# Three-layer compressed field interactions over embeddings, then a three-layer dense top network

A Trainium2 kernel in raw Bass, and a series of changes to it. Each change is traced through the code, then its result is given.

For each of 64 chunks of eight samples, Pool gathers embedding rows and stores them to `x_rows`, and SP loads them into `fields`, `single` and the partner tiles. For each unit DVE multiplies operand tiles into `z`, ACT and DVE split `z` into `z_hi` and `z_lo`, and PE accumulates both against split weights in the PSUM tensors `mix`; one unit of layer 1 stays unsplit in `z_whole`. Finished passes are added, transposed and activated, and the hidden half goes through DRAM to become the next layer's operand, while the direct half is summed into `mixed`. `SCHEDULE` interleaves the layers, 18 units a step, and counting semaphores such as `products_made` and `fields_loaded` order the engines. The opening splits 17 weight pieces through three `raw` buffers, and the closing runs the dense top layers on `mixed`.

## The inputs

The reference program's inputs, by name, type and shape:

~~~text
dense_ctx: float32 [512, 16]
ids: int32 [512, 39]
tbl_0: float32 [12500, 32]
tbl_1: float32 [12500, 32]
tbl_2: float32 [12500, 32]
tbl_3: float32 [1000, 32]
tbl_4: float32 [1250, 32]
tbl_5: float32 [1000, 32]
tbl_6: float32 [125000, 32]
tbl_7: float32 [1000, 32]
tbl_8: float32 [12500, 32]
tbl_9: float32 [12500, 32]
tbl_10: float32 [125000, 32]
tbl_11: float32 [1000, 32]
tbl_12: float32 [125000, 32]
tbl_13: float32 [12500, 32]
tbl_14: float32 [125000, 32]
tbl_15: float32 [12500, 32]
tbl_16: float32 [12500, 32]
tbl_17: float32 [125000, 32]
tbl_18: float32 [1250, 32]
tbl_19: float32 [1250, 32]
tbl_20: float32 [12500, 32]
tbl_21: float32 [125000, 32]
tbl_22: float32 [1000, 32]
tbl_23: float32 [1000, 32]
tbl_24: float32 [1250, 32]
tbl_25: float32 [1250, 32]
tbl_26: float32 [12500, 32]
tbl_27: float32 [1250, 32]
tbl_28: float32 [1000, 32]
tbl_29: float32 [1250, 32]
tbl_30: float32 [1250, 32]
tbl_31: float32 [1000, 32]
tbl_32: float32 [12500, 32]
tbl_33: float32 [12500, 32]
tbl_34: float32 [12500, 32]
tbl_35: float32 [1000, 32]
tbl_36: float32 [1250, 32]
tbl_37: float32 [1000, 32]
tbl_38: float32 [12500, 32]
W_top1: float32 [416, 512]
b_top1: float32 [512]
W_top2: float32 [512, 256]
b_top2: float32 [256]
W_top3: float32 [256, 1]
L0_rec_W0: float32 [1521, 200]
L0_rec_W1: float32 [3900, 200]
L0_rec_W2: float32 [3900, 200]
L0_rec_b0: float32 [200]
L0_rec_b1: float32 [200]
L0_rec_b2: float32 [200]
~~~

## The kernel

This version passes the check below.

~~~python
from contextlib import ExitStack
import concourse.bass as bass
from concourse import mybir
F32 = mybir.dt.float32
F32R = mybir.dt.float32r
I32 = mybir.dt.int32
U32 = mybir.dt.uint32
ALU = mybir.AluOpType
ACT = mybir.ActivationFunctionType
AX = mybir.AxisListType
BATCH, FIELDS, DIM = 512, 39, 32
HIDDEN, MIX = 100, 200
CONTEXT, TOP1, TOP2 = 16, 512, 256
TOP1_ROWS = HIDDEN + CONTEXT // 4
P = 128
GROUPS, FIELD_TILES = 5, 8
LANES, HIDDEN_TILES = 25, 4
ROWS = GROUPS * LANES
CHUNK_BATCH = 8
CHUNK = CHUNK_BATCH * DIM
CHUNKS = BATCH // CHUNK_BATCH
BLOCKS = CHUNK // P
GATHERS = 3
GATHER = FIELDS * CHUNK_BATCH // GATHERS
assert GATHER * GATHERS == FIELDS * CHUNK_BATCH and GATHER <= P
DISTANCES = FIELDS // 2 + 1
TURNS = 3
PARTNER_TILES = (DISTANCES + TURNS - 1) // TURNS
PAIR_ROWS = TURNS * FIELDS
REPEATED = TURNS * PARTNER_TILES - 1
assert FIELDS % 2 == 1 and PAIR_ROWS <= P and FIELDS + REPEATED >= GROUPS * FIELD_TILES
UNIT = 4
TILES_OF_LAYER = [PARTNER_TILES, FIELD_TILES * HIDDEN_TILES, FIELD_TILES * HIDDEN_TILES]
ROWS_OF_LAYER = [PAIR_ROWS, ROWS, ROWS]
UNITS_OF_LAYER = [(tiles + UNIT - 1) // UNIT for tiles in TILES_OF_LAYER]
UNITS_PER_STEP = sum(UNITS_OF_LAYER)
PASSES_PER_STEP = 3
WHOLE = {1: 3}
SPLIT_PER_STEP = UNITS_PER_STEP - len(WHOLE)
SLOTS = 3
ADD, TURN, ACTIVATE = SLOTS, 3, SLOTS + 3
DIRECT_HALVES = [(1,), (1,), (0, 1)]
SUM_BATCH = 4
FINISHED = ACTIVATE + 2 * CHUNK_BATCH // SUM_BATCH
def sums_at(p, distance):
    parts = [(half, b) for half in DIRECT_HALVES[p.layer] for b in range(0, CHUNK_BATCH, SUM_BATCH)]
    k = distance - ACTIVATE - (p.layer < 2)
    return parts[k:k + 1] if k >= 0 else []
LAYER0_AFTER = 5
STEP = [(1, 0, 0, LAYER0_AFTER), (0, 1, 0, UNITS_OF_LAYER[0]), (1, 0, LAYER0_AFTER, UNITS_OF_LAYER[1]),
        (2, -1, 0, UNITS_OF_LAYER[2])]
OPENING = [(0, 0), (0, 1), (1, 0)]
CLOSING = [(1, CHUNKS - 1), (2, CHUNKS - 2), (2, CHUNKS - 1)]
def whole_passes(passes):
    return [(layer, chunk, n) for layer, chunk in passes for n in range(UNITS_OF_LAYER[layer])]
SCHEDULE = whole_passes(OPENING) + [(layer, step + ahead, n) for step in range(1, CHUNKS - 1)
                                    for layer, ahead, first, end in STEP for n in range(first, end)]
SCHEDULE += whole_passes(CLOSING)
POSITION = {unit: k for k, unit in enumerate(SCHEDULE)}
IS_WHOLE = [WHOLE.get(layer) == n for layer, _, n in SCHEDULE]
ORDER = [(layer, chunk) for layer, chunk, n in SCHEDULE if n == UNITS_OF_LAYER[layer] - 1]
NUMBER = {p: n for n, p in enumerate(ORDER)}
LOOP_FIRST = 3
def tiles_in(layer, n):
    return min(UNIT, TILES_OF_LAYER[layer] - UNIT * n)
def bank_of(layer, chunk):
    return {(0, 1): 3, (1, 0): 2, (2, CHUNKS - 1): 3}.get((layer, chunk), layer)
class Pass:
    def __init__(self, layer, chunk, like=None):
        self.layer, self.chunk = layer, chunk
        self.fixed = isinstance(chunk, int)
        self.like = chunk if self.fixed else like
        self.units = UNITS_OF_LAYER[layer]
        self.bank = bank_of(layer, chunk) if self.fixed else layer
    def number(self, back=0):
        if self.fixed:
            return NUMBER[self.layer, self.chunk - back]
        return self.chunk * PASSES_PER_STEP + (NUMBER[self.layer, self.like - back] - self.like * PASSES_PER_STEP)
    def before_in_banks(self):
        if not self.fixed:
            return self.number(back=1) + 1
        start = POSITION[self.layer, self.chunk, 0]
        before = [n + 1 for n, p in enumerate(ORDER) if bank_of(*p) == self.bank and POSITION[(*p, 0)] < start]
        return before[-1] if before else None
    def unit(self, n=0):
        first = POSITION[self.layer, self.like, n]
        return first if self.fixed else self.chunk * UNITS_PER_STEP + (first - self.like * UNITS_PER_STEP)
    def all_units(self):
        return self.unit(self.units - 1) + 1
    def whole(self, n):
        return WHOLE.get(self.layer) == n
    def split(self, n, fixed=False):
        first = IS_WHOLE[:POSITION[self.layer, self.like, n]].count(False)
        return first if self.fixed or fixed else self.chunk * SPLIT_PER_STEP + (first - self.like * SPLIT_PER_STEP)
    def slot(self, n):
        return self.split(n, fixed=True) % SLOTS
    def before_in_slot(self, n):
        unit = POSITION[self.layer, self.like, n]
        same = [u for u in range(unit) if IS_WHOLE[u] == self.whole(n)]
        places = 1 if self.whole(n) else SLOTS
        return None if len(same) < places else self.unit(n) + (same[-places] + 1 - unit)
class Run:
    def __init__(self, p, first, end):
        self.p, self.first, self.end = p, first, end
    def ends_pass(self):
        return self.p is not None and self.end == self.p.units
def all_of(layer, chunk):
    return Run(Pass(layer, chunk), 0, UNITS_OF_LAYER[layer])
def step_runs(c, like):
    passes = {layer: Pass(layer, c + ahead, like + ahead) for layer, ahead, _, _ in STEP}
    return [Run(passes[layer], first, end) for layer, _, first, end in STEP]
class Segment:
    def __init__(self, runs, behind=(), ahead=None, fresh=False, pieces=None):
        self.runs, self.behind, self.ahead = runs, list(behind), ahead
        self.fresh, self.pieces = fresh, pieces or {}
    def timeline(self):
        ends, at = {}, -sum(r.end - r.first for r in self.behind)
        for r in self.behind + self.runs:
            at += r.end - r.first
            if r.ends_pass():
                ends[at - 1] = r.p
        units = [(r.p, n) for r in self.runs for n in range(r.first, r.end)]
        following = units[1:] + [(self.ahead, 0) if self.ahead else (None, 0)]
        steps = [(p, n, q, m) for (p, n), (q, m) in zip(units, following)]
        if not self.ahead:
            steps += [(None, 0, None, 0)] * FINISHED
        for k, (p, n, q, m) in enumerate(steps):
            yield p, n, q, m, {k - e: done for e, done in ends.items() if k > e}, self.pieces.get(k, ())
def run_segments(engine, run):
    first, second, third = [all_of(*p) for p in OPENING]
    opening = [first, Run(None, 0, ACTIVATE - 1), second, third]
    run(Segment(opening, (), Pass(1, 1), fresh=True, pieces=PIECES_AFTER))
    run(Segment(step_runs(1, 1), opening, Pass(1, 2)))
    run(Segment(step_runs(2, 2), step_runs(1, 1), Pass(1, 3)))
    with engine.Fori(LOOP_FIRST, CHUNKS - 1 - (SLOTS - 1), SLOTS) as c:
        for s in range(SLOTS):
            like = LOOP_FIRST + s
            run(Segment(step_runs(c + s, like), step_runs(c + s - 1, like - 1), Pass(1, c + s + 1, like + 1)))
    run(Segment([all_of(*p) for p in CLOSING], step_runs(CHUNKS - 2, CHUNKS - 2)))
PIECES = [(layer, n) for layer in range(3) for n in range(UNITS_OF_LAYER[layer]) if WHOLE.get(layer) != n]
RAWS = 3
PIECES_BEFORE = range(0, 5)
PIECES_AFTER = {1: range(5, 9), 4: range(9, 11), 5: range(11, 13), 7: range(13, 14), 8: range(14, 15),
                9: range(15, 16), 10: range(16, len(PIECES))}
def split_places(layer, n):
    first = UNIT * (n - (n > WHOLE.get(layer, n)))
    return slice(first, first + tiles_in(layer, n))
def tower(nc, table, context_t, ids, table_start, identity, w0, w0_mirror, w1, w2, biases,
          w_top1, b_top1, w_top2, b_top2, w_top3, out):
    with ExitStack() as whole:
        def sb(stack, name, shape, dt=F32):
            return stack.enter_context(nc.sbuf_tensor(name, shape, dt))
        def sem(name):
            return whole.enter_context(nc.semaphore(name))
        x_rows = nc.dram_tensor("x_rows", (CHUNKS, FIELDS + REPEATED, CHUNK), F32, kind="Internal").ap()
        hidden_rows = [nc.dram_tensor(f"hidden_rows{n}", (HIDDEN, CHUNK), F32, kind="Internal").ap() for n in range(2)]
        w = [sb(whole, f"w{layer}_split", [P, TILES_OF_LAYER[layer] - (layer in WHOLE) * UNIT, 2, MIX], F32R)
             for layer in range(3)]
        w_whole = sb(whole, "w_whole", [P, len(WHOLE), UNIT, MIX])
        mixed = sb(whole, "mixed", [P, 4, BATCH])
        bias = sb(whole, "bias", [P, 3, 2])
        top1_bias = sb(whole, "top1_bias", [P, TOP1 // P])
        top2_bias = sb(whole, "top2_bias", [P, TOP2 // P])
        ident = sb(whole, "ident", [P, P])
        all_ids = sb(whole, "all_ids", [P, CHUNKS, GATHERS], I32)
        first_rows = sb(whole, "first_rows", [P, GATHERS], I32)
        rows_now = sb(whole, "rows_now", [P, GATHERS], I32)
        gathered = sb(whole, "gathered", [P, GATHERS, DIM])
        with ExitStack() as main:
            fields = [None] * SLOTS
            fields[1] = sb(main, "fields1", [P, FIELD_TILES, CHUNK])
            hidden1 = sb(main, "hidden1", [P, HIDDEN_TILES, CHUNK])
            fields[0] = sb(main, "fields0", [P, FIELD_TILES, CHUNK])
            single = sb(main, "single", [P, CHUNK])
            partners = sb(main, "partners", [P, PARTNER_TILES - UNIT, CHUNK])
            z = [sb(main, f"z{n}", [P, UNIT, CHUNK]) for n in range(SLOTS)]
            z_hi = [sb(main, f"z_hi{n}", [P, UNIT, CHUNK], F32R) for n in range(SLOTS)]
            z_lo = [sb(main, f"z_lo{n}", [P, UNIT, CHUNK], F32R) for n in range(SLOTS)]
            z_whole = sb(main, "z_whole", [P, UNIT, CHUNK])
            cross = sb(main, "cross", [P, BLOCKS, MIX])
            total = sb(main, "total", [P, BLOCKS, MIX])
            hidden_out = [sb(main, f"hidden_out{n}", [P, CHUNK]) for n in range(2)]
            hidden2 = [sb(main, "hidden2_0", [P, HIDDEN_TILES, CHUNK])]
            with ExitStack() as opening:
                raw = [sb(opening, f"raw{n}", [P, UNIT, MIX]) for n in range(RAWS)]
            mirror = [z[n + 1][:, :, 0:MIX] for n in range(UNITS_OF_LAYER[0])]
            fields[2] = sb(main, "fields2", [P, FIELD_TILES, CHUNK])
            hidden2 += [sb(main, f"hidden2_{n}", [P, HIDDEN_TILES, CHUNK]) for n in (1, 2)]
        closing = whole.enter_context(ExitStack())
        top1 = sb(closing, "top1", [P, 4, TOP1])
        top2 = sb(closing, "top2", [P, TOP1 // P, TOP2])
        top3 = sb(closing, "top3", [P, TOP2 // P])
        t1 = sb(closing, "t1", [P, TOP1 // P, BATCH])
        t2 = sb(closing, "t2", [P, TOP2 // P, BATCH])
        y_row = sb(closing, "y_row", [P, BATCH])
        mix = [whole.enter_context(nc.psum_tensor(f"mix{n}", [P, BLOCKS, 2 * CHUNK], F32)) for n in range(4)]
        raw_loaded = [sem(f"raw_loaded{n}") for n in range(RAWS)]
        mirror_loaded = sem("mirror_loaded")
        w0_folded = sem("w0_folded")
        whole_loaded = sem("whole_loaded")
        w_hi_made = sem("w_hi_made")
        w_lo_made = sem("w_lo_made")
        small_loaded = sem("small_loaded")
        ids_loaded = sem("ids_loaded")
        rows_made = sem("rows_made")
        rows_gathered = sem("rows_gathered")
        rows_stored = sem("rows_stored")
        fields_loaded = sem("fields_loaded")
        pairs_loaded = sem("pairs_loaded")
        products_made = sem("products_made")
        hi_made = sem("hi_made")
        lo_made = sem("lo_made")
        units_mixed = sem("units_mixed")
        cross_copied = sem("cross_copied")
        totals_made = sem("totals_made")
        passes_turned = sem("passes_turned")
        passes_summed = sem("passes_summed")
        hidden_activated = [sem(f"hidden_activated{n}") for n in range(2)]
        hidden_stored = [sem(f"hidden_stored{n}") for n in range(2)]
        hidden_loaded = [sem(f"hidden_loaded{n}") for n in range(2)]
        top1_loaded, top23_loaded = sem("top1_loaded"), sem("top23_loaded")
        t1_mixed, t1_made = sem("t1_mixed"), sem("t1_made")
        t2_mixed, t2_made = sem("t2_mixed"), sem("t2_made")
        y_mixed, y_made, y_stored = sem("y_mixed"), sem("y_made"), sem("y_stored")
        waits_passed = {"sp": sem("sp_waits_passed"), "pool": sem("pool_waits_passed")}
        block = whole.enter_context(nc.Block())
        def wait_alone(engine, name, semaphore, count):
            engine.wait_ge(semaphore, count)
            engine.sem_inc(waits_passed[name], 1)
        def hidden_of(p):
            if p.layer == 1:
                return hidden2[p.like % SLOTS]
            return hidden2[2] if p.fixed and p.chunk == 0 else hidden1
        def partner_tiles(c, like):
            return hidden2[0 if isinstance(c, int) and c == 1 else like % SLOTS], partners
        def unit_area(p, n):
            return slice(0, ROWS_OF_LAYER[p.layer]), slice(0, tiles_in(p.layer, n))
        def turned(p):
            return mix[p.bank][0:HIDDEN, :, 0:CHUNK]
        def t1_bank(m):
            return mix[m // 2][:, m % 2]
        @block.sync
        def _(sp):
            def load_fields(c, like):
                wait_alone(sp, "sp", rows_stored, c * 48 + 48)
                rows = x_rows[bass.ds(c, 1), 0:GROUPS * FIELD_TILES, :].rearrange("c (g i) s -> (c g) (i s)", i=FIELD_TILES)
                sp.dma_start(fields[like % SLOTS][0:ROWS].rearrange("p i s -> p (i s)"),
                             rows.unsqueeze(1).to_broadcast([GROUPS, LANES, FIELD_TILES * CHUNK])
                             ).then_inc(fields_loaded, 16)
                sp.dma_start(single[0:PAIR_ROWS, :],
                             x_rows[bass.ds(c, 1), 0:FIELDS, :].to_broadcast([TURNS, FIELDS, CHUNK])
                             ).then_inc(pairs_loaded, 16)
                for n, tiles in enumerate(partner_tiles(c, like)):
                    count = tiles_in(0, n)
                    first = x_rows[bass.ds(c, 1), UNIT * n:UNIT * n + count, :]
                    source = bass.AP(tensor=first.tensor, offset=first.offset,
                                     ap=[[PARTNER_TILES * CHUNK, TURNS], [CHUNK, FIELDS], [1, count * CHUNK]])
                    sp.dma_start(tiles[0:PAIR_ROWS].rearrange("p i s -> p (i s)"), source).then_inc(pairs_loaded, 16)
            def move_hidden(p, last_user):
                wait_alone(sp, "sp", hidden_activated[p.layer], p.chunk + 1)
                if last_user:
                    wait_alone(sp, "sp", products_made, last_user.all_units())
                if not p.fixed or p.chunk > 0:
                    wait_alone(sp, "sp", hidden_loaded[p.layer], p.chunk * 16)
                sp.dma_start(hidden_rows[p.layer], hidden_out[p.layer][0:HIDDEN, :]).then_inc(hidden_stored[p.layer], 16)
                wait_alone(sp, "sp", hidden_stored[p.layer], p.chunk * 16 + 16)
                rows = hidden_rows[p.layer].rearrange("(l j) s -> l (j s)", j=HIDDEN_TILES)
                sp.dma_start(hidden_of(p)[0:ROWS].rearrange("p j s -> p (j s)"),
                             rows.unsqueeze(0).to_broadcast([GROUPS, LANES, HIDDEN_TILES * CHUNK])
                             ).then_inc(hidden_loaded[p.layer], 16)
            def load_raw(n):
                layer, unit = PIECES[n]
                if n >= RAWS:
                    sp.wait_ge(w_lo_made, n + 1 - RAWS)
                tiles = slice(UNIT * unit, UNIT * unit + tiles_in(layer, unit))
                sp.dma_start(raw[n % RAWS][0:ROWS_OF_LAYER[layer], 0:tiles_in(layer, unit)],
                             (w0, w1, w2)[layer][:, tiles]).then_inc(raw_loaded[n % RAWS], 16)
            for n in range(UNITS_OF_LAYER[0]):
                load_raw(n)
                sp.dma_start(mirror[n][0:PAIR_ROWS, 0:tiles_in(0, n)], w0_mirror[:, UNIT * n:UNIT * n + tiles_in(0, n)]
                             ).then_inc(mirror_loaded, 16)
            load_raw(2)
            for k, layer in enumerate(WHOLE):
                sp.dma_start(w_whole[0:ROWS, k], (w0, w1, w2)[layer][:, UNIT * WHOLE[layer]:UNIT * WHOLE[layer] + UNIT]
                             ).then_inc(whole_loaded, 16)
            for tile, source in [(bias[0:HIDDEN], biases), (top1_bias[:], b_top1), (top2_bias[:], b_top2),
                                 (ident[:], identity), (mixed[HIDDEN:TOP1_ROWS], context_t)]:
                sp.dma_start(tile, source).then_inc(small_loaded, 16)
            for n in range(UNITS_OF_LAYER[0] + 1, 5):
                load_raw(n)
            load_fields(0, 0)
            for n in range(5, 9):
                load_raw(n)
            sp.wait_ge(products_made, UNITS_OF_LAYER[0])
            load_fields(1, 1)
            for n in range(9, 14):
                load_raw(n)
            def run(segment):
                step = segment.runs[0].p
                if step.layer == 1 and segment.ahead:
                    last_user = Pass(1, 0) if step.fixed and step.chunk == 1 else Pass(2, step.chunk - 2, step.like - 2)
                    wait_alone(sp, "sp", products_made, last_user.all_units())
                    load_fields(step.chunk + 1, step.like + 1)
                ended = [r.p for r in segment.behind[-1:] + segment.runs[:-1] if r.ends_pass()]
                for p in ended:
                    if p.layer < 2:
                        move_hidden(p, step if p.layer == 0 and step.layer == 1 else None)
                    if p.fixed and (p.layer, p.chunk) == (0, 0):
                        for n in range(14, len(PIECES)):
                            load_raw(n)
                if segment.pieces:
                    sp.wait_ge(w_lo_made, len(PIECES))
                if not segment.ahead:
                    sp.wait_ge(products_made, step.all_units())
                    sp.dma_start(top1[0:TOP1_ROWS], w_top1).then_inc(top1_loaded, 16)
            run_segments(sp, run)
            sp.wait_ge(y_made, 1)
            sp.dma_start(out, y_row[0:1, :]).then_inc(y_stored, 16)
            sp.wait_ge(y_stored, 16)
        @block.gpsimd
        def _(pool):
            pool.wait_ge(ids_loaded, 32)
            with pool.Fori(0, CHUNKS) as c:
                pool.tensor_tensor(rows_now[0:GATHER, :],
                                   all_ids[0:GATHER, bass.ds(c, 1), :].rearrange("p c q -> p (c q)"),
                                   first_rows[0:GATHER, :], ALU.add).then_inc(rows_made, 1)
                wait_alone(pool, "pool", rows_made, c + 1)
                for q in range(GATHERS):
                    pool.indirect_dma_start(
                        out=gathered[0:GATHER, q, :], out_offset=None, in_=table,
                        in_offset=bass.IndirectOffsetOnAxis(ap=rows_now[0:GATHER, q:q + 1].bitcast(U32), axis=0),
                    ).then_inc(rows_gathered, 16)
                wait_alone(pool, "pool", rows_gathered, c * (16 * GATHERS) + 16 * GATHERS)
                pool.dma_start(x_rows[bass.ds(c, 1), 0:FIELDS, :].rearrange("c f (b d) -> (c f b) d", d=DIM)
                               .rearrange("(q p) d -> p q d", p=GATHER),
                               gathered[0:GATHER]).then_inc(rows_stored, 16)
                whole_gather = GATHER // CHUNK_BATCH
                for q, count in enumerate((whole_gather, REPEATED - whole_gather)):
                    first = FIELDS + whole_gather * q
                    pool.dma_start(x_rows[bass.ds(c, 1), first:first + count, :].rearrange("c f (b d) -> (c f b) d", d=DIM),
                                   gathered[0:count * CHUNK_BATCH, q, :]).then_inc(rows_stored, 16)
                wait_alone(pool, "pool", rows_stored, c * 48 + 48)
        @block.scalar
        def _(act):
            act.dma_start(all_ids[0:GATHER], ids).then_inc(ids_loaded, 16)
            act.dma_start(first_rows[0:GATHER], table_start).then_inc(ids_loaded, 16)
            def split_weights(pieces):
                for n in pieces:
                    layer, unit = PIECES[n]
                    if layer == 0:
                        act.wait_ge(w0_folded, n + 1)
                    else:
                        act.wait_ge(raw_loaded[n % RAWS], 16 * (n // RAWS) + 16)
                    rows = slice(0, ROWS_OF_LAYER[layer])
                    act.activation(w[layer][rows, split_places(layer, unit), 0, :],
                                   raw[n % RAWS][rows, 0:tiles_in(layer, unit)], ACT.Copy).then_inc(w_hi_made, 1)
            def make_hi(p, n):
                act.wait_ge(products_made, p.unit(n) + 1)
                if p.before_in_slot(n) is not None:
                    act.wait_ge(units_mixed, p.before_in_slot(n))
                act.activation(z_hi[p.slot(n)][unit_area(p, n)], z[p.slot(n)][unit_area(p, n)], ACT.Copy
                               ).then_inc(hi_made, 1)
            def copy_cross(p):
                act.wait_ge(units_mixed, p.all_units())
                act.activation(cross[:], mix[p.bank][:, :, MIX:2 * MIX], ACT.Copy).then_inc(cross_copied, 1)
            def activate(p):
                act.wait_ge(passes_turned, p.number() + 1)
                if p.layer < 2:
                    if not p.fixed or p.chunk > 0:
                        act.wait_ge(hidden_stored[p.layer], p.chunk * 16)
                    act.activation(hidden_out[p.layer][0:HIDDEN, :], turned(p)[:, 0], ACT.Relu,
                                   bias=bias[0:HIDDEN, p.layer, 0:1]).then_inc(hidden_activated[p.layer], 1)
            def sum_direct(p, half, first):
                row = 2 + half if p.layer == 2 else p.layer
                for b in range(first, first + SUM_BATCH):
                    columns = turned(p)[:, half, DIM * b:DIM * (b + 1)]
                    last = act.activation(columns, columns, ACT.Relu, bias=bias[0:HIDDEN, p.layer, half:half + 1],
                                          accum_out=mixed[0:HIDDEN, row, bass.ds(p.chunk * CHUNK_BATCH + b, 1)])
                if (half, first + SUM_BATCH) == (1, CHUNK_BATCH):
                    last.then_inc(passes_summed, 1)
            def run(segment):
                for p, n, _, _, ended, pieces in segment.timeline():
                    if ACTIVATE in ended:
                        activate(ended[ACTIVATE])
                    if ADD in ended:
                        copy_cross(ended[ADD])
                    if p and not p.whole(n):
                        make_hi(p, n)
                    for distance in sorted(ended, reverse=True):
                        for half, first in sums_at(ended[distance], distance):
                            sum_direct(ended[distance], half, first)
                    split_weights(pieces)
            split_weights(PIECES_BEFORE)
            act.wait_ge(small_loaded, 16 * 5)
            run_segments(act, run)
            act.wait_ge(products_made, CHUNKS * UNITS_PER_STEP)
            act.dma_start(top2[:], w_top2.rearrange("(k p) n -> p k n", p=P)).then_inc(top23_loaded, 16)
            act.dma_start(top3[:], w_top3).then_inc(top23_loaded, 16)
            for m in range(TOP1 // P):
                act.wait_ge(t1_mixed, m + 1)
                act.activation(t1[:, m], t1_bank(m), ACT.Relu, bias=top1_bias[:, m:m + 1]).then_inc(t1_made, 1)
            for m in range(TOP2 // P):
                act.wait_ge(t2_mixed, m + 1)
                act.activation(t2[:, m], mix[2][:, m], ACT.Relu, bias=top2_bias[:, m:m + 1]).then_inc(t2_made, 1)
            act.wait_ge(y_mixed, 1)
            act.activation(y_row[0:1, :], mix[3][0:1, 0, :], ACT.Copy).then_inc(y_made, 1)
        @block.vector
        def _(dve):
            for n in range(UNITS_OF_LAYER[0]):
                dve.wait_ge(raw_loaded[n], 16)
                dve.wait_ge(mirror_loaded, 16 * UNITS_OF_LAYER[0])
                area = slice(0, PAIR_ROWS), slice(0, tiles_in(0, n))
                dve.tensor_tensor(raw[n][area], raw[n][area], mirror[n][area], ALU.add).then_inc(w0_folded, 1)
            def split_weights(pieces):
                for n in pieces:
                    layer, unit = PIECES[n]
                    rows = slice(0, ROWS_OF_LAYER[layer])
                    split = w[layer][rows, split_places(layer, unit)]
                    dve.wait_ge(w_hi_made, n + 1)
                    dve.tensor_tensor(split[:, :, 1, :], raw[n % RAWS][rows, 0:tiles_in(layer, unit)],
                                      split[:, :, 0, :].bitcast(F32), ALU.subtract).then_inc(w_lo_made, 1)
            def make_products(p, n):
                j, i = divmod(n * UNIT, FIELD_TILES)
                if p.layer == 0:
                    if n == 0:
                        dve.wait_ge(pairs_loaded, p.chunk * 48 + 48)
                        dve.wait_ge(fields_loaded, p.chunk * 16 + 16)
                    factors, other = partner_tiles(p.chunk, p.like)[n][unit_area(p, n)], single[0:PAIR_ROWS, :]
                else:
                    if n == 0:
                        dve.wait_ge(hidden_loaded[p.layer - 1], p.chunk * 16 + 16)
                    factors = fields[p.like % SLOTS][0:ROWS, i:i + UNIT, :]
                    other = hidden_of(Pass(p.layer - 1, p.chunk, p.like))[0:ROWS, j, :]
                if p.whole(n):
                    if p.before_in_slot(n) is not None:
                        dve.wait_ge(units_mixed, p.before_in_slot(n))
                elif not p.fixed or p.split(n) >= SLOTS:
                    dve.wait_ge(lo_made, p.split(n) + 1 - SLOTS)
                place = z_whole if p.whole(n) else z[p.slot(n)]
                rows, tiles = unit_area(p, n)
                dve.tensor_tensor(place[rows, tiles], factors,
                                  other.unsqueeze(1).to_broadcast([rows.stop, tiles.stop, CHUNK]),
                                  ALU.mult).then_inc(products_made, 1)
            def make_lo(p, n):
                dve.wait_ge(hi_made, p.split(n) + 1)
                if p.before_in_slot(n) is not None:
                    dve.wait_ge(units_mixed, p.before_in_slot(n))
                area = unit_area(p, n)
                dve.tensor_tensor(z_lo[p.slot(n)][area], z[p.slot(n)][area], z_hi[p.slot(n)][area].bitcast(F32),
                                  ALU.subtract).then_inc(lo_made, 1)
            def add_cross(p):
                dve.wait_ge(cross_copied, p.number() + 1)
                if not p.fixed or p.number() > 0:
                    dve.wait_ge(passes_turned, p.number())
                dve.tensor_tensor(total[:], mix[p.bank][:, :, 0:MIX], cross[:], ALU.add).then_inc(totals_made, 1)
            def run(segment):
                if segment.fresh:
                    make_products(segment.runs[0].p, 0)
                for p, n, q, m, ended, pieces in segment.timeline():
                    if q:
                        make_products(q, m)
                    if ADD in ended:
                        add_cross(ended[ADD])
                    if p and not p.whole(n):
                        make_lo(p, n)
                    split_weights(pieces)
            split_weights(PIECES_BEFORE)
            run_segments(dve, run)
        @block.tensor
        def _(pe):
            def mix_unit(p, n):
                if n == 0 and p.before_in_banks() is not None:
                    pe.wait_ge(passes_summed, p.before_in_banks())
                if p.fixed and p.chunk == 0 and not p.whole(n):
                    pe.wait_ge(w_lo_made, PIECES.index((p.layer, n)) + 1)
                if p.whole(n):
                    pe.wait_ge(products_made, p.unit(n) + 1)
                    if p.fixed:
                        pe.wait_ge(whole_loaded, 16 * len(WHOLE))
                    for k in range(UNIT):
                        for b in range(BLOCKS):
                            mm = pe.matmul(mix[p.bank][:, b, 0:MIX], z_whole[0:ROWS, k, P * b:P * (b + 1)],
                                           w_whole[0:ROWS, list(WHOLE).index(p.layer), k, :], start=False,
                                           stop=(n == p.units - 1 and k == UNIT - 1), skip_group_check=True)
                    mm.then_inc(units_mixed, 1)
                    return
                rows = slice(0, ROWS_OF_LAYER[p.layer])
                weights = w[p.layer][rows, split_places(p.layer, n)]
                last_tile = tiles_in(p.layer, n) - 1
                for made, part, columns in ((hi_made, z_hi, 2), (lo_made, z_lo, 1)):
                    pe.wait_ge(made, p.split(n) + 1)
                    for k in range(last_tile + 1):
                        for b in range(BLOCKS):
                            mm = pe.matmul(mix[p.bank][:, b, 0:columns * MIX],
                                           part[p.slot(n)][rows, k, P * b:P * (b + 1)],
                                           weights[:, k, 0:columns, :].rearrange("p c n -> p (c n)"),
                                           start=(n == 0 and k == 0 and part is z_hi),
                                           stop=(n == p.units - 1 and k == last_tile and part is z_lo),
                                           skip_group_check=True)
                mm.then_inc(units_mixed, 1)
            def turn(p):
                pe.wait_ge(totals_made, p.number() + 1)
                for b in range(BLOCKS):
                    for half in range(2):
                        last = pe.transpose(turned(p)[:, half, P * b:P * (b + 1)],
                                            total[:, b, HIDDEN * half:HIDDEN * (half + 1)], ident[:])
                last.then_inc(passes_turned, 1)
            def run(segment):
                for p, n, _, _, ended, pieces in segment.timeline():
                    if TURN in ended:
                        turn(ended[TURN])
                    if p:
                        mix_unit(p, n)
            pe.wait_ge(small_loaded, 16 * 5)
            run_segments(pe, run)
            pe.wait_ge(top1_loaded, 16)
            pe.wait_ge(passes_summed, NUMBER[1, CHUNKS - 1] + 1)
            for m in range(TOP1 // P):
                for k in range(2):
                    pe.matmul(t1_bank(m), top1[0:TOP1_ROWS, k, P * m:P * (m + 1)], mixed[0:TOP1_ROWS, k, :],
                              start=(k == 0), stop=False)
            pe.wait_ge(passes_summed, len(ORDER))
            for m in range(TOP1 // P):
                for k in range(2, 4):
                    mm = pe.matmul(t1_bank(m), top1[0:TOP1_ROWS, k, P * m:P * (m + 1)], mixed[0:TOP1_ROWS, k, :],
                                   start=False, stop=(k == 3))
                mm.then_inc(t1_mixed, 1)
            pe.wait_ge(top23_loaded, 16 * 2)
            for m in range(TOP2 // P):
                for k in range(TOP1 // P):
                    if m == 0:
                        pe.wait_ge(t1_made, k + 1)
                    mm = pe.matmul(mix[2][:, m], top2[:, k, P * m:P * (m + 1)], t1[:, k], start=(k == 0),
                                   stop=(k == TOP1 // P - 1))
                mm.then_inc(t2_mixed, 1)
            for k in range(TOP2 // P):
                pe.wait_ge(t2_made, k + 1)
                mm = pe.matmul(mix[3][0:1, 0, :], top3[:, k:k + 1], t2[:, k], start=(k == 0), stop=(k == TOP2 // P - 1))
            mm.then_inc(y_mixed, 1)
def lay_out(inputs):
    import numpy as np
    def given(name):
        return np.asarray(inputs[name])
    tables = [given(f"tbl_{f}") for f in range(FIELDS)]
    starts = np.cumsum([0] + [t.shape[0] for t in tables[:-1]]).astype(np.int32)
    by_row = np.repeat(starts, CHUNK_BATCH).reshape(GATHERS, GATHER)
    by_chunk = given("ids").reshape(CHUNKS, CHUNK_BATCH, FIELDS).transpose(0, 2, 1).reshape(CHUNKS, GATHERS, GATHER)
    arrays = {
        "table": np.concatenate(tables),
        "context_t": np.ascontiguousarray(given("dense_ctx").T.reshape(4, -1, BATCH).transpose(1, 0, 2)),
        "ids": np.ascontiguousarray(by_chunk.transpose(2, 0, 1)),
        "table_start": np.ascontiguousarray(by_row.T),
        "identity": np.eye(P, dtype=np.float32),
    }
    raw = given("L0_rec_W0").reshape(FIELDS, FIELDS, MIX)
    w0 = np.zeros((TURNS, FIELDS, PARTNER_TILES, MIX), raw.dtype)
    w0_mirror = np.zeros_like(w0)
    m = np.arange(FIELDS)
    for distance in range(DISTANCES):
        turn, tile = divmod(distance, PARTNER_TILES)
        partner = (m + distance) % FIELDS
        w0[turn, :, tile] = raw[m, partner]
        if distance:
            w0_mirror[turn, :, tile] = raw[partner, m]
    arrays["w0"], arrays["w0_mirror"] = (a.reshape(PAIR_ROWS, PARTNER_TILES, MIX) for a in (w0, w0_mirror))
    for layer in (1, 2):
        raw = given(f"L0_rec_W{layer}").reshape(FIELDS, HIDDEN, MIX)
        padded = np.zeros((GROUPS * FIELD_TILES, HIDDEN, MIX), raw.dtype)
        padded[:FIELDS] = raw
        tiled = padded.reshape(GROUPS, FIELD_TILES, LANES, HIDDEN_TILES, MIX).transpose(0, 2, 3, 1, 4)
        arrays[f"w{layer}"] = np.ascontiguousarray(tiled.reshape(ROWS, -1, MIX))
    biases = np.stack([given(f"L0_rec_b{n}") for n in range(3)])
    arrays["biases"] = np.ascontiguousarray(biases.reshape(3, 2, HIDDEN).transpose(2, 0, 1))
    raw = given("W_top1")
    of_mixed, of_context = (a.reshape(4, -1, TOP1) for a in (raw[:4 * HIDDEN], raw[4 * HIDDEN:]))
    arrays["w_top1"] = np.ascontiguousarray(np.concatenate([of_mixed, of_context], axis=1).transpose(1, 0, 2))
    arrays["b_top1"] = np.ascontiguousarray(given("b_top1").reshape(TOP1 // P, P).T)
    arrays["w_top2"] = given("W_top2")
    arrays["b_top2"] = np.ascontiguousarray(given("b_top2").reshape(TOP2 // P, P).T)
    arrays["w_top3"] = np.ascontiguousarray(given("W_top3").reshape(TOP2 // P, P).T)
    return arrays
def kernel(**inputs):
    import concourse.bacc as bacc
    from concourse.bass_utils import run_bass_kernel_spmd
    nc = bacc.Bacc("TRN2", target_bir_lowering=False, num_devices=1)
    arrays = lay_out(inputs)
    aps = {name: nc.dram_tensor(name, a.shape, mybir.dt.from_np(a.dtype), kind="ExternalInput").ap()
           for name, a in arrays.items()}
    out = nc.dram_tensor("out", (BATCH, 1), F32, kind="ExternalOutput").ap()
    tower(nc, out=out.rearrange("b one -> one b"), **aps)
    result = run_bass_kernel_spmd(nc, [arrays], core_ids=[0])
    return result.results[0]["out"]
~~~

## The check

Each version is built for the chip and then run in the instruction-level simulator with its race detector on. The run must end, and the outputs must be finite and agree with the reference within bounds. A version can fail by a data race (a PSUM bank conflict among them), a semaphore race, a deadlock, NaN or inf, wrong values, a read of memory that it has not written, or a refusal by the build. The simulator fills memory that was never written with NaN and refuses most reads of bytes that still belong to an earlier tile.

## Change 1, to the kernel above

~~~diff
--- before.py
+++ after.py
@@ -140,8 +140,8 @@
 PIECES = [(layer, n) for layer in range(3) for n in range(UNITS_OF_LAYER[layer]) if WHOLE.get(layer) != n]
 RAWS = 3
 PIECES_BEFORE = range(0, 5)
-PIECES_AFTER = {1: range(5, 9), 4: range(9, 11), 5: range(11, 13), 7: range(13, 14), 8: range(14, 15),
-                9: range(15, 16), 10: range(16, len(PIECES))}
+PIECES_AFTER = {1: range(5, 9), 4: range(9, 11), 5: range(11, 12), 7: range(12, 13), 8: range(13, 14),
+                9: range(14, 15), 10: range(15, 16), 11: range(16, len(PIECES))}
 def split_places(layer, n):
     first = UNIT * (n - (n > WHOLE.get(layer, n)))
     return slice(first, first + tiles_in(layer, n))
@@ -242,11 +242,12 @@
         @block.sync
         def _(sp):
             def load_fields(c, like):
-                wait_alone(sp, "sp", rows_stored, c * 48 + 48)
                 rows = x_rows[bass.ds(c, 1), 0:GROUPS * FIELD_TILES, :].rearrange("c (g i) s -> (c g) (i s)", i=FIELD_TILES)
                 sp.dma_start(fields[like % SLOTS][0:ROWS].rearrange("p i s -> p (i s)"),
                              rows.unsqueeze(1).to_broadcast([GROUPS, LANES, FIELD_TILES * CHUNK])
                              ).then_inc(fields_loaded, 16)
+            def load_pairs(c, like):
+                wait_alone(sp, "sp", rows_stored, c * 48 + 48)
                 sp.dma_start(single[0:PAIR_ROWS, :],
                              x_rows[bass.ds(c, 1), 0:FIELDS, :].to_broadcast([TURNS, FIELDS, CHUNK])
                              ).then_inc(pairs_loaded, 16)
@@ -288,26 +289,31 @@
                 sp.dma_start(tile, source).then_inc(small_loaded, 16)
             for n in range(UNITS_OF_LAYER[0] + 1, 5):
                 load_raw(n)
-            load_fields(0, 0)
+            load_pairs(0, 0)
             for n in range(5, 9):
                 load_raw(n)
+            load_fields(0, 0)
+            for n in range(9, 12):
+                load_raw(n)
             sp.wait_ge(products_made, UNITS_OF_LAYER[0])
-            load_fields(1, 1)
-            for n in range(9, 14):
-                load_raw(n)
+            load_pairs(1, 1)
+            load_raw(12)
             def run(segment):
                 step = segment.runs[0].p
                 if step.layer == 1 and segment.ahead:
                     last_user = Pass(1, 0) if step.fixed and step.chunk == 1 else Pass(2, step.chunk - 2, step.like - 2)
                     wait_alone(sp, "sp", products_made, last_user.all_units())
+                    load_pairs(step.chunk + 1, step.like + 1)
                     load_fields(step.chunk + 1, step.like + 1)
                 ended = [r.p for r in segment.behind[-1:] + segment.runs[:-1] if r.ends_pass()]
                 for p in ended:
                     if p.layer < 2:
                         move_hidden(p, step if p.layer == 0 and step.layer == 1 else None)
                     if p.fixed and (p.layer, p.chunk) == (0, 0):
-                        for n in range(14, len(PIECES)):
+                        for n in range(13, len(PIECES)):
                             load_raw(n)
+                        sp.wait_ge(products_made, Pass(1, 0).unit() + 1)
+                        load_fields(1, 1)
                 if segment.pieces:
                     sp.wait_ge(w_lo_made, len(PIECES))
                 if not segment.ahead:
@@ -424,11 +430,14 @@
                 if p.layer == 0:
                     if n == 0:
                         dve.wait_ge(pairs_loaded, p.chunk * 48 + 48)
-                        dve.wait_ge(fields_loaded, p.chunk * 16 + 16)
                     factors, other = partner_tiles(p.chunk, p.like)[n][unit_area(p, n)], single[0:PAIR_ROWS, :]
                 else:
                     if n == 0:
                         dve.wait_ge(hidden_loaded[p.layer - 1], p.chunk * 16 + 16)
+                        if p.fixed and p.chunk == 0:
+                            dve.wait_ge(fields_loaded, 16)
+                    if p.layer == 1 and n == LAYER0_AFTER and not (p.fixed and p.chunk == CHUNKS - 1):
+                        dve.wait_ge(fields_loaded, p.chunk * 16 + 32)
                     factors = fields[p.like % SLOTS][0:ROWS, i:i + UNIT, :]
                     other = hidden_of(Pass(p.layer - 1, p.chunk, p.like))[0:ROWS, j, :]
                 if p.whole(n):
~~~

The change splits `load_pairs` out of `load_fields`, issues `load_fields(1, 1)` later, moves the `fields_loaded` waits to layer 1 and chunk 0, and respaces the weight pieces. Two things are to be checked: whether each `fields_loaded` count is waited for before its buffer is read and before the next load raises it, and whether the new order of `load_raw`, `PIECES_AFTER` and `load_fields` leaves no circular wait.

Chunk c's load raises `fields_loaded` to 16(c + 1). DVE waits for 16 before unit 0 of layer 1, chunk 0. At unit 5 of layer 1, chunk c, it waits for `p.chunk * 16 + 32`, chunk c + 1's count, before any product of that chunk reads `fields`. `load_fields(1, 1)` needs five products, and the fifth stands behind the wait for 16. Chunk 2's load needs 12, and the wait for 32 precedes the tenth. In step c the load of chunk c + 1 needs every unit through step c - 1, including the wait for chunk c. The last wait, 62 * 16 + 32 = 1024, covers all 64 loads.

`load_raw(n)` needs `w_lo_made` at n - 2. Pieces 0 to 8 are split by timeline step 1 and piece 9 at step 4, which frees `load_raw` up to 12. `load_raw(16)` needs piece 13, split at step 8 behind the fifth product; that product needs `fields[0]` and the hidden rows of chunk 0, both issued earlier. `load_fields(1, 1)` then goes out, and DVE first wants it at step 13. No wait closes a circle.

Verdict: it passes the check.

Result: the version passed the check.

## Change 2, on top of change 1

~~~diff
--- before.py
+++ after.py
@@ -145,7 +145,7 @@
 def split_places(layer, n):
     first = UNIT * (n - (n > WHOLE.get(layer, n)))
     return slice(first, first + tiles_in(layer, n))
-def tower(nc, table, context_t, ids, table_start, identity, w0, w0_mirror, w1, w2, biases,
+def tower(nc, table, context_t, ids, identity, w0, w0_mirror, w1, w2, biases,
           w_top1, b_top1, w_top2, b_top2, w_top3, out):
     with ExitStack() as whole:
         def sb(stack, name, shape, dt=F32):
@@ -162,8 +162,7 @@
         top1_bias = sb(whole, "top1_bias", [P, TOP1 // P])
         top2_bias = sb(whole, "top2_bias", [P, TOP2 // P])
         ident = sb(whole, "ident", [P, P])
-        all_ids = sb(whole, "all_ids", [P, CHUNKS, GATHERS], I32)
-        first_rows = sb(whole, "first_rows", [P, GATHERS], I32)
+        all_ids = sb(whole, "all_ids", [P, CHUNKS + 1, GATHERS], I32)
         rows_now = sb(whole, "rows_now", [P, GATHERS], I32)
         gathered = sb(whole, "gathered", [P, GATHERS, DIM])
         with ExitStack() as main:
@@ -276,6 +275,7 @@
                 tiles = slice(UNIT * unit, UNIT * unit + tiles_in(layer, unit))
                 sp.dma_start(raw[n % RAWS][0:ROWS_OF_LAYER[layer], 0:tiles_in(layer, unit)],
                              (w0, w1, w2)[layer][:, tiles]).then_inc(raw_loaded[n % RAWS], 16)
+            sp.dma_start(all_ids[0:GATHER], ids).then_inc(ids_loaded, 16)
             for n in range(UNITS_OF_LAYER[0]):
                 load_raw(n)
                 sp.dma_start(mirror[n][0:PAIR_ROWS, 0:tiles_in(0, n)], w0_mirror[:, UNIT * n:UNIT * n + tiles_in(0, n)]
@@ -290,13 +290,11 @@
             for n in range(UNITS_OF_LAYER[0] + 1, 5):
                 load_raw(n)
             load_pairs(0, 0)
-            for n in range(5, 9):
-                load_raw(n)
-            load_fields(0, 0)
-            for n in range(9, 12):
+            for n in range(5, 12):
                 load_raw(n)
             sp.wait_ge(products_made, UNITS_OF_LAYER[0])
             load_pairs(1, 1)
+            load_fields(0, 0)
             load_raw(12)
             def run(segment):
                 step = segment.runs[0].p
@@ -325,11 +323,11 @@
             sp.wait_ge(y_stored, 16)
         @block.gpsimd
         def _(pool):
-            pool.wait_ge(ids_loaded, 32)
+            pool.wait_ge(ids_loaded, 16)
             with pool.Fori(0, CHUNKS) as c:
                 pool.tensor_tensor(rows_now[0:GATHER, :],
                                    all_ids[0:GATHER, bass.ds(c, 1), :].rearrange("p c q -> p (c q)"),
-                                   first_rows[0:GATHER, :], ALU.add).then_inc(rows_made, 1)
+                                   all_ids[0:GATHER, CHUNKS, :], ALU.add).then_inc(rows_made, 1)
                 wait_alone(pool, "pool", rows_made, c + 1)
                 for q in range(GATHERS):
                     pool.indirect_dma_start(
@@ -348,8 +346,6 @@
                 wait_alone(pool, "pool", rows_stored, c * 48 + 48)
         @block.scalar
         def _(act):
-            act.dma_start(all_ids[0:GATHER], ids).then_inc(ids_loaded, 16)
-            act.dma_start(first_rows[0:GATHER], table_start).then_inc(ids_loaded, 16)
             def split_weights(pieces):
                 for n in pieces:
                     layer, unit = PIECES[n]
@@ -557,8 +553,7 @@
     arrays = {
         "table": np.concatenate(tables),
         "context_t": np.ascontiguousarray(given("dense_ctx").T.reshape(4, -1, BATCH).transpose(1, 0, 2)),
-        "ids": np.ascontiguousarray(by_chunk.transpose(2, 0, 1)),
-        "table_start": np.ascontiguousarray(by_row.T),
+        "ids": np.ascontiguousarray(np.concatenate([by_chunk, by_row[None]]).transpose(2, 0, 1)),
         "identity": np.eye(P, dtype=np.float32),
     }
     raw = given("L0_rec_W0").reshape(FIELDS, FIELDS, MIX)
~~~

The change packs the table starts into `all_ids` as an extra last entry loaded by one `sp` transfer, and issues `load_fields(0, 0)` after `load_pairs(1, 1)`. Two things are to be checked: whether `all_ids[0:GATHER, CHUNKS, :]` holds the matching starts once `ids_loaded` reaches 16, and whether nothing `sp` waits for before `load_fields(0, 0)` depends on `fields[0]`.

`ids` is now `np.concatenate([by_chunk, by_row[None]]).transpose(2, 0, 1)`, of shape 104 by 65 by 3. Element [r, 64, q] is `by_row[q, r]`, what `table_start` held at [r, q], and `by_chunk` uses the same field * 8 + sample order. `CHUNKS` is 64, so `all_ids[0:GATHER, CHUNKS, :]` pairs each id with its table's start. One SP transfer fills all 65 entries and raises `ids_loaded` by 16; with ACT's two transfers gone, Pool's wait for 16 is the full count of that transfer.

Ahead of `load_fields(0, 0)` SP waits for `w_lo_made` up to 9 in `load_raw(11)`, for `products_made` at 2, and for `rows_stored` at 96. Pieces 0 to 8 are split by timeline step 1, behind two layer 0 products, which read `single` and the partner tiles loaded by `load_pairs(0, 0)`. Pool's stores wait for none of this. `fields[0]` is first read by the fifth product, behind `dve.wait_ge(fields_loaded, 16)`, and `load_fields(1, 1)` still follows `products_made` at 5. Chunk 0's rows were stored before either wait on `rows_stored` passed.

Verdict: it passes the check.

Result: the version passed the check.

## Change 3, to the kernel above

~~~diff
--- before.py
+++ after.py
@@ -424,7 +424,6 @@
                 if p.layer == 0:
                     if n == 0:
                         dve.wait_ge(pairs_loaded, p.chunk * 48 + 48)
-                        dve.wait_ge(fields_loaded, p.chunk * 16 + 16)
                     factors, other = partner_tiles(p.chunk, p.like)[n][unit_area(p, n)], single[0:PAIR_ROWS, :]
                 else:
                     if n == 0:
~~~

The change removes the wait on `fields_loaded` from the first unit of layer 0 in `make_products`, the only wait on that semaphore. Two things are to be checked: whether layer 0's products read only buffers whose landing `pairs_loaded` counts, and whether some remaining wait orders the layer 1 and layer 2 reads of `fields` after the transfer in `load_fields` has landed.

`load_fields` issues three transfers on `pairs_loaded`: one into `single` and one for each of the two partner tiles, 3 * 16 = 48 a chunk. Layer 0 multiplies `partner_tiles(p.chunk, p.like)[n]` by `single[0:PAIR_ROWS, :]`, so `p.chunk * 48 + 48` covers all it reads. SP loads the next chunk's pairs after `products_made` shows both layer 0 units made. This place holds.

The remaining transfer of `load_fields` fills `fields[like % SLOTS]` and carries `.then_inc(fields_loaded, 16)`. It is issued for chunks 0 to 63, so the semaphore climbs to 64 * 16 = 1024. With the line gone, `fields_loaded` remains only where it is created and where it is raised. Layer 1 waits for `hidden_loaded[0]` and layer 2 for `hidden_loaded[1]`, which count transfers from `hidden_rows`. The Trainium skill's page "DMA: Bandwidth & Descriptors" says that completion is not FIFO per issuing engine and that the ordering an author has is the completion semaphore. No engine is ordered after any of the 64 increments, neither at the products nor at the program's end, which is a semaphore race on `fields_loaded`.

Verdict: it fails with a semaphore race.

Result: the version failed with a semaphore race.

~~~text
SemaphoreRace: The program ends on core 0 but no engine of the core is ordered after these semaphore increments. Wait for each on core 0 before the program ends (a plain Pool drain also waits for Pool's own DMAs):
  semaphore $113 fields_loaded: SP (I-69) (incremented it to 16), SP (I-84) (incremented it to 32), SP (I-123) (incremented it to 48), 60 more, and last SP (I-310) (incremented it to 1024)
~~~
